# A change to a kernel

A Trainium2 kernel in raw Bass. Each change is traced through the code before it is run; then its result is given, and at the end why.

## The inputs

From the reference program:

~~~python
kernel_name = 'mk_dlrm_tower_d1_rec_r8_547c8e'
~~~

The reference program's inputs, by name, type and shape:

~~~text
r_bottom_output: float32 [512, 128]
ids: int32 [512, 26]
tbl_0: float32 [125000, 128]
tbl_1: float32 [1000, 128]
tbl_2: float32 [1000, 128]
tbl_3: float32 [12500, 128]
tbl_4: float32 [1000, 128]
tbl_5: float32 [12500, 128]
tbl_6: float32 [12500, 128]
tbl_7: float32 [12500, 128]
tbl_8: float32 [1250, 128]
tbl_9: float32 [12500, 128]
tbl_10: float32 [12500, 128]
tbl_11: float32 [12500, 128]
tbl_12: float32 [1250, 128]
tbl_13: float32 [1250, 128]
tbl_14: float32 [12500, 128]
tbl_15: float32 [1250, 128]
tbl_16: float32 [1000, 128]
tbl_17: float32 [1000, 128]
tbl_18: float32 [1000, 128]
tbl_19: float32 [1250, 128]
tbl_20: float32 [1000, 128]
tbl_21: float32 [1000, 128]
tbl_22: float32 [1250, 128]
tbl_23: float32 [1250, 128]
tbl_24: float32 [1000, 128]
tbl_25: float32 [1000, 128]
W_top1: float32 [479, 512]
b_top1: float32 [512]
W_top2: float32 [512, 256]
b_top2: float32 [256]
W_top3: float32 [256, 1]
~~~

## The kernel

This version passes the check below.

~~~python
from contextlib import ExitStack
import concourse.bass as bass
from concourse import mybir
F32 = mybir.dt.float32
F32R = mybir.dt.float32r
I32 = mybir.dt.int32
I16 = mybir.dt.int16
ALU = mybir.AluOpType
ACT = mybir.ActivationFunctionType
B = 512
D = 128
TABLES = 26
NF = TABLES + 1
LANES = 128
TILES = B // LANES
Q = 4
QP = 32
FP = 28
U = LANES // Q
LOOKED_UP = [1, 2, 4, 8, 16, 17, 12, 18, 20, 13, 21, 24, 15, 25]
LONG = [8, 12, 13, 15]
NL = len(LOOKED_UP)
GATHERED = [i for i in range(TABLES) if i not in LOOKED_UP]
NG = len(GATHERED)
SLOTS = [i + 1 for i in GATHERED + LOOKED_UP] + [0]
GROUP = 4
GROUPS = [range(a, min(a + GROUP, NG)) for a in range(0, NG, GROUP)]
TURNS = len(GROUPS)
KP = 125
KCS = (8, 10)
MAX_KC = max(KCS)
MAX_HALF = MAX_KC // 2
SPREAD = 112
DELTAS = NF // 2
ZG = 9
ZC = NF // ZG
ZK = ZG * DELTAS
H1, H2 = 512, 256
M1, M2 = H1 // 128, H2 // 128
UNIT = 16
UNITS = U // UNIT
STEPS = 4
STEP = U // STEPS
BANKS = 2
GPS = 3
TOP = 3
LOOK = 4
WARM_UP = 3
WARM_ON = 2
OH_RING = 4
PARTS = 2
PART = B // PARTS
HL_RING = 2
STORES = ((0, 1), (1, 2), (2, TILES))
RAW_RING = 4
FIRST = 4
FAR_RING = 3
def slot_of(j):
    return NG + j
def chunks(j):
    return KCS[1] if LOOKED_UP[j] in LONG else KCS[0]
def by_act(j):
    return LOOKED_UP[j] in LONG
def act_made(j):
    return sum(by_act(i) for i in range(j + 1))
def base_column(j):
    return 1 if LOOKED_UP[j] in LONG else 0
def work_order():
    order = []
    behind = {2: (0, 0), 3: (0, 1), 4: (0, 2), 6: (1, 0), 7: (1, 1), 9: (1, 2)}
    order += [("compare", 0, 0)]
    for j in range(NL - 2):
        order += [("compare", j + 1, 0), ("look", j, 0)]
        if j in behind:
            order.append(("turn", *behind[j]))
    order += [("compare", NL - 1, 0), ("part", NL - 2, 0), ("part", NL - 2, 1), ("part", NL - 1, 0), ("part", NL - 1, 1),
              ("turn", 2, 0), ("turn", 2, 1),
              ("gram", 0, 0), ("part", NL - 2, 2), ("gram", 0, 1), ("part", NL - 2, 3),
              ("gram", 0, 2), ("part", NL - 1, 2), ("turn", 2, 2), ("gram", 0, 3), ("part", NL - 1, 3),
              ("turn", 3, 0), ("bottom", 0, 0), ("bottom", 0, 1), ("gram", 1, 0), ("turn", 3, 1), ("bottom", 1, 0),
              ("gram", 1, 1), ("pairs", 0, 0), ("gram", 1, 2), ("l1", 0, 0), ("l1", 0, 1), ("gram", 1, 3),
              ("l1", 0, 2), ("l1", 0, 3), ("turn", 3, 2), ("bottom", 1, 1),
              ("gram", 2, 0), ("l2", 0, 0), ("gram", 2, 1), ("l2", 0, 1), ("pairs", 1, 0), ("bottom", 2, 0),
              ("gram", 2, 2), ("l1", 1, 0), ("l1", 1, 1), ("gram", 2, 3), ("l1", 1, 2), ("l1", 1, 3), ("bottom", 2, 1),
              ("gram", 3, 0), ("l2", 1, 0), ("gram", 3, 1), ("pairs", 2, 0), ("l2", 1, 1), ("l3", 0, 0),
              ("gram", 3, 2), ("l1", 2, 0), ("l1", 2, 1), ("gram", 3, 3), ("l1", 2, 2), ("l1", 2, 3),
              ("bottom", 3, 0), ("bottom", 3, 1), ("l2", 2, 0), ("l2", 2, 1), ("pairs", 3, 0), ("l3", 1, 0),
              ("l1", 3, 0), ("l1", 3, 1), ("l1", 3, 2), ("l1", 3, 3), ("l2", 3, 0), ("l2", 3, 1),
              ("l3", 2, 0), ("l3", 3, 0)]
    return order
ORDER = work_order()
USES = [s for s in ORDER if s[0] in ("turn", "pairs", "l2", "l3")]
def bank(step, i, part=0):
    return USES.index((step, i, part)) % BANKS
def gram_bank(t, unit):
    return (UNITS * t + unit) % GPS
def top_bank(n):
    return GPS + (n + 1) % TOP
def look_bank(j):
    return (j - NL + 2) % LOOK
def spread_bank(j):
    return LOOK + j if j < 2 else look_bank(j)
def part_bank(j, samples):
    return look_bank(j) + 2 * samples
def paired(j):
    return j % 2 == 1
def turn_count(t, g):
    return TURNS * t + g + 1
def tower(nc, bottom, ids, ids_t, ids_16, tables, w1, b1, w2, b2, w3, out):
    ctx = ExitStack()
    with ctx:
        def sb(name, shape, dt=F32):
            return ctx.enter_context(nc.sbuf_tensor(name, shape, dt))
        def sem(name):
            return ctx.enter_context(nc.semaphore(name))
        with (nc.sbuf_tensor("ids_b", [128, NL - FIRST, B], I16) as ids_b, nc.sbuf_tensor("far", [KP, FAR_RING, B], F32) as far,
              nc.sbuf_tensor("away", [KP, B], F32) as away, nc.sbuf_tensor("idt_h", [NL, B], I16) as idt_h,
              nc.sbuf_tensor("idt_i", [NL, B], I32) as idt_i, nc.sbuf_tensor("idt", [128, B], F32R) as idt,
              nc.sbuf_tensor("pick", [128, FIRST], F32R) as pick):
            pass
        gram = sb("gram", [128, 2, NF, U])
        pairs = sb("pairs", [128, NF - 1 + DELTAS, QP])
        zt = sb("zt", [ZK, 2, ZC, LANES])
        h1 = sb("h1", [128, 2, M1, LANES])
        h2 = sb("h2", [128, 2, M2, LANES])
        z = sb("z", [128, NF * DELTAS])
        y = sb("y", [1, B])
        ids_sb = sb("ids_sb", [128, TILES * TABLES], I32)
        bot = sb("bot", [128, B])
        rows = sb("rows", [128, TILES, NG, D])
        emb = sb("emb", [128, TILES, LANES, FP])
        raw = sb("raw", [KP, RAW_RING, MAX_KC * D])
        hi = sb("hi", [KP, HL_RING, MAX_KC * D], F32R)
        lo = sb("lo", [KP, HL_RING, MAX_KC * D], F32R)
        onehot = sb("onehot", [KP, OH_RING, MAX_HALF, B], F32R)
        row_i = sb("row_i", [KP, len(KCS)], I32)
        scrap = sb("scrap", [KP, 1])
        neg_row = sb("neg_row", [KP, len(KCS)])
        ident = sb("ident", [128, 128])
        w1z = sb("w1z", [ZK, ZC, H1])
        w1b = sb("w1b", [128, H1])
        w2_sb = sb("w2_sb", [128, M1, H2])
        w3_sb = sb("w3_sb", [128, M2])
        b1_sb = sb("b1_sb", [128, M1])
        b2_sb = sb("b2_sb", [128, M2])
        ring = ctx.enter_context(nc.psum_tensor("ring", [128, BANKS, 512], F32))
        acc = ctx.enter_context(nc.psum_tensor("acc", [128, GPS + TOP, 512], F32))
        ids_in = sem("ids_in")
        bot_in = sem("bot_in")
        w_in = sem("w_in")
        w1b_in = sem("w1b_in")
        first_raw_in = sem("first_raw_in")
        raw_in = [sem(f"raw_in{k}") for k in range(RAW_RING)]
        rows_in = [[sem(f"rows_in{t}_{g}") for g in range(TURNS)] for t in range(TILES)]
        out_done = sem("out_done")
        ident_set = sem("ident_set")
        ones_set = sem("ones_set")
        row_set = sem("row_set")
        row_ready = sem("row_ready")
        hi_ready = sem("hi_ready")
        lo_ready = sem("lo_ready")
        idb_in = [sem(f"idb_in{k}") for k in range((NL - FIRST) // 2)]
        idt_in = sem("idt_in")
        idt_zero = sem("idt_zero")
        idt_ready = sem("idt_ready")
        idt_stored = sem("idt_stored")
        pick_ready = sem("pick_ready")
        first_ready = sem("first_ready")
        ids_spread = sem("ids_spread")
        far_ready = sem("far_ready")
        away_ready = sem("away_ready")
        oh_dve = sem("oh_dve")
        oh_act = sem("oh_act")
        oh_used = sem("oh_used")
        part_done = sem("part_done")
        emb_part = sem("emb_part")
        turned = sem("turned")
        emb_look = sem("emb_look")
        emb_bot = sem("emb_bot")
        emb_turned = sem("emb_turned")
        gram_done = sem("gram_done")
        cut_act = sem("cut_act")
        cut_dve = sem("cut_dve")
        pairs_ready = sem("pairs_ready")
        z_ready = sem("z_ready")
        pairs_done = sem("pairs_done")
        zt_ready = sem("zt_ready")
        l1_done = sem("l1_done")
        h1_ready = sem("h1_ready")
        l2_done = sem("l2_done")
        h2_act = sem("h2_act")
        h2_dve = sem("h2_dve")
        l3_done = sem("l3_done")
        y_ready = sem("y_ready")
        block = ctx.enter_context(nc.Block())
        @block.sync
        def _(sp):
            def load_rows(j, c0, c1, landed):
                table = tables[LOOKED_UP[j]].rearrange("(p k) d -> p (k d)", k=chunks(j))
                for p0, p1 in ((0, SPREAD), (SPREAD, KP)):
                    sp.dma_start(raw[p0:p1, j % RAW_RING, c0 * D:c1 * D],
                                 table[p0:p1, c0 * D:c1 * D]).then_inc(landed, 16)
            def load_ids(k):
                sp.dma_start(ids_b[:, 2 * k:2 * k + 2, :].rearrange("p j b -> p (j b)"),
                             ids_16[FIRST + 2 * k:FIRST + 2 * k + 2, :].rearrange("j b -> (j b)").unsqueeze(0)
                             .broadcast_to([128, 2 * B])).then_inc(idb_in[k], 16)
            sp.dma_start(idt_i[:], ids_t).then_inc(idt_in, 16)
            load_rows(0, 0, chunks(0) // 2, first_raw_in)
            load_rows(0, chunks(0) // 2, chunks(0), raw_in[0])
            load_rows(1, 0, chunks(1), raw_in[1])
            load_rows(2, 0, chunks(2), raw_in[2])
            load_rows(3, 0, chunks(3), raw_in[3])
            sp.wait_ge(idt_stored, 16)
            load_ids(0)
            for j in range(RAW_RING, NL):
                sp.wait_ge(lo_ready, 2 * (j - RAW_RING + 1))
                load_rows(j, 0, chunks(j), raw_in[j % RAW_RING])
                if j % 2 and (j - 3) // 2 < len(idb_in):
                    load_ids((j - 3) // 2)
                if j == NL // 2 - 2:
                    sp.dma_start(bot[:], bottom).then_inc(bot_in, 16)
            sp.dma_start(w1b[:], w1[ZC * ZK:, :]).then_inc(w1b_in, 16)
            sp.dma_start(w1z[:], w1[0:ZC * ZK, :].rearrange("(c k) n -> k c n", c=ZC)).then_inc(w_in, 16)
            sp.dma_start(w2_sb[:], w2.rearrange("(c k) n -> k c n", c=M1)).then_inc(w_in, 16)
            sp.dma_start(w3_sb[:], w3).then_inc(w_in, 16)
            sp.dma_start(b1_sb[:], b1).then_inc(w_in, 16)
            sp.dma_start(b2_sb[:], b2).then_inc(w_in, 16)
            for a, b in STORES:
                sp.wait_ge(y_ready, b)
                sp.dma_start(out[a * LANES:b * LANES, :].rearrange("b o -> o b"),
                             y[:, a * LANES:b * LANES]).then_inc(out_done, 16)
            sp.wait_ge(out_done, 16 * len(STORES))
        @block.gpsimd
        def _(pool):
            for a, n in enumerate(KCS):
                nc.gpsimd.iota(row_i[:, a:a + 1], pattern=[[1, 1]], base=0, channel_multiplier=n).then_inc(row_set, 1)
            pool.wait_ge(ones_set, 1)
            nc.gpsimd.affine_select(out=ident[:], in_=ident[:], compare_op=ALU.is_equal, fill=0.0, base=0,
                                    pattern=[[-1, 128]], channel_multiplier=1).then_inc(ident_set, 1)
            pool.wait_ge(ids_in, 16)
            for t in range(TILES):
                for g, slots in enumerate(GROUPS):
                    for slot in slots:
                        table = GATHERED[slot]
                        col = t * TABLES + table
                        nc.gpsimd.indirect_dma_start(
                            out=rows[:, t, slot, :], out_offset=None, in_=tables[table],
                            in_offset=bass.IndirectOffsetOnAxis(ap=ids_sb[:, col:col + 1], axis=0),
                        ).then_inc(rows_in[t][g], 16)
        @block.scalar
        def _(act):
            def split(j, half=0):
                if j >= HL_RING:
                    act.wait_ge(oh_used, 2 * (j - HL_RING + 1))
                if j == 0:
                    each = chunks(0) // 2 * D
                    act.wait_ge(raw_in[0] if half else first_raw_in, 32)
                    part = slice(half * each, (half + 1) * each)
                    nc.scalar.copy(hi[:, 0, part], raw[:, 0, part]).then_inc(hi_ready, 1)
                    return
                act.wait_ge(raw_in[j % RAW_RING], 32 * (j // RAW_RING + 1))
                nc.scalar.copy(hi[:, j % HL_RING, 0:chunks(j) * D], raw[:, j % RAW_RING, 0:chunks(j) * D]
                               ).then_inc(hi_ready, 2)
            def difference(j):
                if j < FIRST:
                    act.wait_ge(ids_spread, j + 1)
                    of = acc[0:KP, spread_bank(j), :]
                else:
                    act.wait_ge(idb_in[(j - FIRST) // 2], 16)
                    of = ids_b[0:KP, j - FIRST, :]
                if j >= FAR_RING:
                    act.wait_ge(oh_dve, 2 * (j - FAR_RING + 1))
                c = base_column(j)
                nc.scalar.activation(far[:, j % FAR_RING, :], of, ACT.Identity,
                                     bias=neg_row[:, c:c + 1]).then_inc(far_ready, 1)
            act.dma_start(ids_sb[:], ids).then_inc(ids_in, 16)
            act.wait_ge(row_ready, 1)
            nc.scalar.activation(scrap[:], neg_row[:, 0:1], ACT.Abs)
            for step, t, part in ORDER:
                if step == "compare":
                    if t == 0:
                        difference(0)
                        act.wait_ge(idt_ready, 1)
                        act.dma_start(ids_16, idt_h[:]).then_inc(idt_stored, 16)
                        split(0, 0)
                        difference(1)
                        split(0, 1)
                    elif t < HL_RING:
                        split(t)
                    if by_act(t):
                        if act_made(t) > 1:
                            act.wait_ge(oh_act, act_made(t) - 1)
                        act.wait_ge(far_ready, t + 1)
                        nc.scalar.activation(away[:], far[:, t % FAR_RING, :], ACT.Abs).then_inc(away_ready, 1)
                        act.wait_ge(away_ready, act_made(t))
                        n = 2 * t
                        if n >= OH_RING:
                            act.wait_ge(oh_used, n - OH_RING + 1)
                        nc.scalar.activation(onehot[:, n % OH_RING, 0, :], away[:], ACT.Relu,
                                             bias=1.0, scale=-1.0).then_inc(oh_act, 1)
                    if 0 < t < NL - 1:
                        difference(t + 1)
                elif step == "look":
                    if t + HL_RING < NL:
                        split(t + HL_RING)
                    if paired(t):
                        first, b = slot_of(t - 1), look_bank(t - 1)
                        act.wait_ge(oh_used, 2 * (t + 1))
                        nc.scalar.copy(emb[:, :, :, first:first + 2],
                                       acc[:, b:b + 2, :].rearrange("d j (t p) -> d t p j", t=TILES)
                                       ).then_inc(emb_look, 2)
                    if t == NL // 2:
                        act.wait_ge(bot_in, 16)
                        nc.scalar.copy(emb[:, :, :, NF - 1].rearrange("d t (u q) -> d t q u", q=Q),
                                       bot[:].rearrange("d (t q u) -> d t q u", t=TILES, q=Q)).then_inc(emb_bot, 1)
                elif step == "part":
                    samples, half = divmod(part, 2)
                    if (t, half) == (NL - 1, 1):
                        first, b = slot_of(NL - 2), part_bank(NL - 2, samples)
                        act.wait_ge(part_done, samples + 1)
                        nc.scalar.copy(emb[:, samples * TILES // PARTS:(samples + 1) * TILES // PARTS, :, first:first + 2],
                                       acc[:, b:b + 2, 0:PART].rearrange("d j (t p) -> d t p j", p=LANES)
                                       ).then_inc(emb_part, 1)
                elif step == "turn":
                    act.wait_ge(turned, turn_count(t, part))
                    b = bank(step, t, part)
                    slots = GROUPS[part]
                    n = len(slots)
                    nc.scalar.copy(emb[:, t, :, slots[0]:slots[0] + n],
                                   ring[:, b, 0:n * LANES].rearrange("d (p f) -> d p f", f=n)
                                   ).then_inc(emb_turned, 1)
                elif step == "gram":
                    if part != STEPS // UNITS - 1:
                        continue
                    if t >= 2:
                        act.wait_ge(pairs_ready, 2 * (t - 1))
                    act.wait_ge(gram_done, t * UNITS + 1)
                    nc.scalar.copy(gram[:, t % 2, :, 0:UNIT].rearrange("p g u -> p u g"),
                                   acc[:, gram_bank(t, 0), 0:UNIT * NF].rearrange("p (u g) -> p u g", g=NF)
                                   ).then_inc(cut_act, 1)
                elif step == "pairs":
                    if t >= 2:
                        act.wait_ge(l1_done, 2 * (t - 1))
                    act.wait_ge(pairs_done, t + 1)
                    b = bank(step, t)
                    nc.scalar.copy(zt[:, t % 2, :, :], ring[0:ZK, b, 0:ZC * LANES].rearrange("k (c p) -> k c p", c=ZC)
                                   ).then_inc(zt_ready, 1)
                elif step == "l1":
                    if t == 0:
                        act.wait_ge(w_in, 16 * 5)
                    if t >= 2:
                        act.wait_ge(l2_done, M2 * (t - 1))
                    half, m = divmod(part, M1 // 2)
                    if m == 0:
                        continue
                    act.wait_ge(l1_done, 2 * t + half + 1)
                    for n in range(M1 // 2):
                        m = M1 // 2 * half + n
                        nc.scalar.activation(h1[:, t % 2, m, :], acc[:, top_bank(2 * t + half), n * LANES:(n + 1) * LANES],
                                             ACT.Relu, bias=b1_sb[:, m:m + 1]).then_inc(h1_ready, 1)
                elif step == "l2":
                    if t >= 2:
                        act.wait_ge(l3_done, t - 1)
                    if t == TILES - 1 and part == 1:
                        continue
                    b = bank(step, t, part)
                    act.wait_ge(l2_done, M2 * t + part + 1)
                    nc.scalar.activation(h2[:, t % 2, part, :], ring[:, b, 0:LANES], ACT.Relu,
                                         bias=b2_sb[:, part:part + 1]).then_inc(h2_act, 1)
                elif step == "l3":
                    b = bank(step, t)
                    act.wait_ge(l3_done, t + 1)
                    nc.scalar.copy(y[0:1, t * LANES:(t + 1) * LANES], ring[0:1, b, 0:LANES]).then_inc(y_ready, 1)
        @block.vector
        def _(dve):
            nc.vector.memset(ident[:], 1.0).then_inc(ones_set, 1)
            nc.vector.memset(idt[:].bitcast(F32), 0.0).then_inc(idt_zero, 1)
            dve.wait_ge(row_set, len(KCS))
            nc.vector.tensor_scalar(neg_row[:], row_i[:], -1.0, None, ALU.mult).then_inc(row_ready, 1)
            dve.wait_ge(ident_set, 1)
            nc.vector.tensor_copy(pick[:], ident[:, 0:FIRST]).then_inc(pick_ready, 1)
            dve.wait_ge(idt_in, 16)
            dve.wait_ge(idt_zero, 1)
            nc.vector.tensor_copy(idt[0:NL, :], idt_i[:]).then_inc(first_ready, 1)
            nc.vector.tensor_copy(idt_h[:], idt_i[:]).then_inc(idt_ready, 1)
            def rest(t, half):
                start, end = half * chunks(t) // 2 * D, (half + 1) * chunks(t) // 2 * D
                dve.wait_ge(hi_ready, 2 * t + half + 1)
                if t >= HL_RING:
                    dve.wait_ge(oh_used, 2 * (t - HL_RING + 1))
                nc.vector.tensor_tensor(lo[:, t % HL_RING, start:end], raw[:, t % RAW_RING, start:end],
                                        hi[:, t % HL_RING, start:end].bitcast(F32),
                                        ALU.subtract).then_inc(lo_ready, 1)
            for step, t, part in ORDER:
                if step == "compare":
                    dve.wait_ge(far_ready, t + 1)
                    for half in range(2):
                        n = 2 * t + half
                        if n >= OH_RING:
                            dve.wait_ge(oh_used, n - OH_RING + 1)
                        for k in range(1 if by_act(t) and half == 0 else 0, chunks(t) // 2):
                            c = half * chunks(t) // 2 + k
                            ins = nc.vector.tensor_scalar(onehot[:, n % OH_RING, k, :], far[:, t % FAR_RING, :], float(c),
                                                          None, ALU.is_equal)
                        ins.then_inc(oh_dve, 1)
                        rest(t, half)
                elif step == "gram":
                    if part != STEPS - 1:
                        continue
                    if t >= 2:
                        dve.wait_ge(pairs_ready, 2 * (t - 1))
                    dve.wait_ge(gram_done, t * UNITS + 2)
                    nc.vector.tensor_copy(gram[:, t % 2, :, UNIT:2 * UNIT].rearrange("p g u -> p u g"),
                                          acc[:, gram_bank(t, 1), 0:UNIT * NF].rearrange("p (u g) -> p u g", g=NF)
                                          ).then_inc(cut_dve, 1)
                    dve.wait_ge(cut_dve, t + 1)
                    dve.wait_ge(cut_act, t + 1)
                    if t:
                        dve.wait_ge(z_ready, t)
                    nc.vector.transpose(pairs[:, 0:NF - 1, :], gram[:, t % 2, 1:NF, :]).then_inc(pairs_ready, 1)
                    nc.vector.transpose(pairs[:, NF - 1:, :], gram[:, t % 2, 0:DELTAS, :]).then_inc(pairs_ready, 1)
                    dve.wait_ge(pairs_ready, 2 * (t + 1))
                    if t:
                        dve.wait_ge(pairs_done, t)
                    start = pairs[:, 0, 0:1]
                    picked = bass.AP(start.tensor, start.offset, [list(start.ap[0]), [QP + 1, NF], [QP, DELTAS]])
                    nc.vector.tensor_copy(z[:].rearrange("p (g e) -> p g e", g=NF), picked).then_inc(z_ready, 1)
                elif step == "l2" and (t, part) == (TILES - 1, 1):
                    dve.wait_ge(w_in, 16 * 5)
                    dve.wait_ge(l3_done, t - 1)
                    b = bank(step, t, 1)
                    dve.wait_ge(l2_done, M2 * t + 2)
                    nc.vector.tensor_scalar(h2[:, t % 2, 1, :], ring[:, b, 0:LANES],
                                            b2_sb[:, 1:2], 0.0, ALU.add, ALU.max).then_inc(h2_dve, 1)
        @block.tensor
        def _(pe):
            def wait_emptied(step, t, part=0):
                n = USES.index((step, t, part))
                if n < BANKS:
                    return
                was, i, g = USES[n - BANKS]
                if was == "turn":
                    pe.wait_ge(emb_turned, turn_count(i, g))
                elif was == "pairs":
                    pe.wait_ge(zt_ready, i + 1)
                elif was == "l2" and (i, g) == (TILES - 1, 1):
                    pe.wait_ge(h2_dve, 1)
                elif was == "l2":
                    pe.wait_ge(h2_act, M2 * i + g + 1)
                elif was == "l3":
                    pe.wait_ge(y_ready, i + 1)
            def warm(count):
                for n in range(count):
                    nc.tensor.matmul(acc[:, 0, 0:LANES], ident[:], ident[:], start=True, stop=True)
            pe.wait_ge(ident_set, 1)
            warm(WARM_UP)
            for step, t, part in ORDER:
                b = bank(step, t, part) if step in ("turn", "pairs", "l2", "l3") else None
                if step == "compare":
                    if t > 0:
                        continue
                    pe.wait_ge(pick_ready, 1)
                    pe.wait_ge(first_ready, 1)
                    for n in range(FIRST):
                        nc.tensor.matmul(acc[:, spread_bank(n), :], pick[:, n:n + 1].broadcast_to([128, 128]), idt[:],
                                         start=True, stop=True).then_inc(ids_spread, 1)
                    warm(WARM_ON)
                elif step == "look":
                    if t >= LOOK:
                        pe.wait_ge(emb_look, (t - LOOK) // 2 * 2 + 2)
                    for half in range(2):
                        n = 2 * t + half
                        pe.wait_ge(oh_dve, n + 1)
                        pe.wait_ge(hi_ready, n + 1)
                        for part_of in (hi, lo):
                            if part_of is lo:
                                pe.wait_ge(lo_ready, n + 1)
                            each = chunks(t) // 2
                            for i in range(each):
                                k = (i + 1) % each if half == 0 and by_act(t) else i
                                c = each * half + k
                                if part_of is hi and c == 0 and by_act(t):
                                    pe.wait_ge(oh_act, act_made(t))
                                mm = nc.tensor.matmul(acc[:, look_bank(t), :], part_of[:, t % HL_RING, c * D:(c + 1) * D],
                                                      onehot[:, n % OH_RING, k, :],
                                                      start=(half == 0 and i == 0 and part_of is hi),
                                                      stop=(half == 1 and i == each - 1 and part_of is lo))
                        mm.then_inc(oh_used, 1)
                elif step == "part":
                    samples, half = divmod(part, 2)
                    b = part_bank(t, samples)
                    if half == 0:
                        pe.wait_ge(emb_look, NL - 4 + 2 * samples)
                    n = 2 * t + half
                    if samples == 0:
                        pe.wait_ge(oh_dve, n + 1)
                        pe.wait_ge(hi_ready, n + 1)
                    each = chunks(t) // 2
                    for part_of in (hi, lo):
                        if samples == 0 and part_of is lo:
                            pe.wait_ge(lo_ready, n + 1)
                        for i in range(each):
                            k = (i + 1) % each if half == 0 and by_act(t) else i
                            c = each * half + k
                            if samples == 0 and part_of is hi and c == 0 and by_act(t):
                                pe.wait_ge(oh_act, act_made(t))
                            mm = nc.tensor.matmul(acc[:, b, 0:PART], part_of[:, t % HL_RING, c * D:(c + 1) * D],
                                                  onehot[:, n % OH_RING, k, samples * PART:(samples + 1) * PART],
                                                  start=(half == 0 and i == 0 and part_of is hi),
                                                  stop=(half == 1 and i == each - 1 and part_of is lo))
                    if (t, half) == (NL - 1, 1):
                        mm.then_inc(part_done, 1)
                elif step == "turn":
                    wait_emptied(step, t, part)
                    slots = GROUPS[part]
                    pe.wait_ge(rows_in[t][part], 16 * len(slots))
                    turn = ring[:, b, 0:len(slots) * LANES].rearrange("d (p f) -> d p f", f=len(slots))
                    for n, slot in enumerate(slots):
                        mm = nc.tensor.transpose(turn[:, :, n], rows[:, t, slot, :],
                                                 ident[:])
                    mm.then_inc(turned, 1)
                elif step == "gram":
                    unit, rest = divmod(part, STEPS // UNITS)
                    if part == 0:
                        if t == 0:
                            pe.wait_ge(emb_bot, 1)
                        pe.wait_ge(emb_part, 1 if t < TILES // PARTS else 2)
                        pe.wait_ge(emb_turned, turn_count(t, TURNS - 1))
                    n = UNITS * t + unit
                    if n == GPS - 1 and rest == 0:
                        pe.wait_ge(emb_part, 2)
                    if n >= GPS and rest == 0:
                        i, half = divmod(n - GPS, UNITS)
                        pe.wait_ge(cut_dve if half else cut_act, i + 1)
                    for k in range(rest * STEP, (rest + 1) * STEP):
                        for q in range(Q):
                            one = emb[:, t, Q * (UNIT * unit + k) + q, 0:NF]
                            mm = nc.tensor.matmul(acc[QP * q:QP * q + NF, gram_bank(t, unit), k * NF:(k + 1) * NF],
                                                  one, one, start=True, stop=True)
                    if rest == STEPS // UNITS - 1:
                        mm.then_inc(gram_done, 1)
                elif step == "pairs":
                    wait_emptied(step, t)
                    pe.wait_ge(z_ready, t + 1)
                    for c in range(ZC):
                        mm = nc.tensor.transpose(ring[0:ZK, b, c * LANES:(c + 1) * LANES],
                                                 z[:, c * ZK:(c + 1) * ZK], ident[:])
                    mm.then_inc(pairs_done, 1)
                elif step == "bottom":
                    n = 2 * t + part
                    if n == 0:
                        pe.wait_ge(w1b_in, 16)
                    if n == 2:
                        pe.wait_ge(emb_part, 2)
                    if n >= TOP:
                        pe.wait_ge(h1_ready, M1 // 2 * (n - TOP + 1))
                    for m in range(M1 // 2):
                        c = M1 // 2 * part + m
                        nc.tensor.matmul(acc[:, top_bank(n), m * LANES:(m + 1) * LANES], w1b[:, c * 128:(c + 1) * 128],
                                         bot[:, t * LANES:(t + 1) * LANES], start=(m == 0), stop=False)
                elif step == "l1":
                    half, m = divmod(part, M1 // 2)
                    if part == 0:
                        pe.wait_ge(zt_ready, t + 1)
                    if t == 0 and part == 0:
                        pe.wait_ge(w_in, 16 * 5)
                    for c in range(ZC):
                        mm = nc.tensor.matmul(acc[:, top_bank(2 * t + half), m * LANES:(m + 1) * LANES],
                                              w1z[:, c, part * 128:(part + 1) * 128], zt[:, t % 2, c, :],
                                              start=False, stop=(m == M1 // 2 - 1 and c == ZC - 1))
                    if part % 2:
                        mm.then_inc(l1_done, 1)
                elif step == "l2":
                    wait_emptied(step, t, part)
                    for k in range(M1):
                        if part == 0:
                            pe.wait_ge(h1_ready, M1 * t + k + 1)
                        mm = nc.tensor.matmul(ring[:, b, 0:LANES], w2_sb[:, k, part * 128:(part + 1) * 128],
                                              h1[:, t % 2, k, :], start=(k == 0), stop=(k == M1 - 1))
                    mm.then_inc(l2_done, 1)
                elif step == "l3":
                    wait_emptied(step, t)
                    for k in range(M2):
                        if t == TILES - 1 and k == 1:
                            pe.wait_ge(h2_dve, 1)
                        else:
                            pe.wait_ge(h2_act, M2 * t + k + 1)
                        mm = nc.tensor.matmul(ring[0:1, b, 0:LANES], w3_sb[:, k:k + 1], h2[:, t % 2, k, :],
                                              start=(k == 0), stop=(k == M2 - 1))
                    mm.then_inc(l3_done, 1)
def pair_rows():
    rows = []
    for g in range(NF):
        for delta in range(1, DELTAS + 1):
            i, j = sorted((SLOTS[g], SLOTS[(g + delta) % NF]))
            rows.append(i * (2 * NF - i - 1) // 2 + j - i - 1)
    return rows
def kernel(**inputs):
    import numpy as np
    import concourse.bacc as bacc
    from concourse.bass_utils import run_bass_kernel_spmd
    nc = bacc.Bacc("TRN2", target_bir_lowering=False, num_devices=1)
    arrays = {}
    def given(name, array):
        array = np.ascontiguousarray(array)
        arrays[name] = array
        return nc.dram_tensor(name, array.shape, mybir.dt.from_np(array.dtype), kind="ExternalInput").ap()
    w1 = np.asarray(inputs["W_top1"])
    order = pair_rows() + list(range(NF * DELTAS, w1.shape[0]))
    ids = np.asarray(inputs["ids"]).reshape(TILES, Q, U, TABLES).transpose(0, 2, 1, 3).reshape(TILES, LANES, TABLES)
    bottom_d = given("bottom_t", np.asarray(inputs["r_bottom_output"]).T)
    ids_d = given("ids", ids.transpose(1, 0, 2).reshape(LANES, TILES * TABLES))
    ids_t_d = given("ids_t", ids.reshape(B, TABLES).T[LOOKED_UP])
    ids_16_d = nc.dram_tensor("ids_16", (NL, B), I16, kind="Internal").ap()
    tables_d = [given(f"tbl_{i}", inputs[f"tbl_{i}"]) for i in range(TABLES)]
    w1_d = given("w1", w1[order])
    b1_d = given("b1", np.asarray(inputs["b_top1"]).reshape(M1, 128).T)
    w2_d = given("w2", inputs["W_top2"])
    b2_d = given("b2", np.asarray(inputs["b_top2"]).reshape(M2, 128).T)
    w3_d = given("w3", np.asarray(inputs["W_top3"]).reshape(M2, 128).T)
    out_d = nc.dram_tensor("out", (B, 1), F32, kind="ExternalOutput").ap()
    tower(nc, bottom_d, ids_d, ids_t_d, ids_16_d, tables_d, w1_d, b1_d, w2_d, b2_d, w3_d, out_d)
    return run_bass_kernel_spmd(nc, [arrays], core_ids=[0]).results[0]["out"]
~~~

## The check

Each version is built for the chip and then run in the instruction-level simulator with its race detector on. The run must end, and the outputs must be finite and agree with the reference within bounds. A version can fail by a data race, a semaphore race, a deadlock, NaN or inf, wrong values, a read of memory that it has not written, or a refusal by the build. The simulator fills memory that was never written with NaN and refuses most reads of bytes that still belong to an earlier tile. The race detector takes semaphore waits and drains, with what follows from them, as order. Queue order serves between TensorE's matmuls and transposes, except in the row-tile case below; on another engine it does not order a compute instruction's write after an earlier compute instruction's read, whatever the distance. It also counts as data races, when nothing orders them, two engines on one PSUM bank and 32-partition quadrant, reads included; two matmuls from different row tiles of one tiling mode into one bank and quadrant; and two Pool instructions in which different Q7 cores both read or both write the same 16 partitions, the cores being counted from each operand's start partition. A wait on an engine's compute instruction covers its earlier compute instructions. Most reads of SBUF or PSUM bytes last written under another tensor's name are refused, padding included.

## Change 1, to the kernel above

~~~diff
--- before.py
+++ after.py
@@ -48,8 +48,6 @@
 WARM_UP = 3
 WARM_ON = 2
 OH_RING = 4
-PARTS = 2
-PART = B // PARTS
 HL_RING = 2
 STORES = ((0, 1), (1, 2), (2, TILES))
 RAW_RING = 4
@@ -69,17 +67,17 @@
     order = []
     behind = {2: (0, 0), 3: (0, 1), 4: (0, 2), 6: (1, 0), 7: (1, 1), 9: (1, 2)}
     order += [("compare", 0, 0)]
-    for j in range(NL - 2):
-        order += [("compare", j + 1, 0), ("look", j, 0)]
+    for j in range(NL):
+        if j + 1 < NL:
+            order.append(("compare", j + 1, 0))
+        order.append(("look", j, 0))
         if j in behind:
             order.append(("turn", *behind[j]))
-    order += [("compare", NL - 1, 0), ("part", NL - 2, 0), ("part", NL - 2, 1), ("part", NL - 1, 0), ("part", NL - 1, 1),
-              ("turn", 2, 0), ("turn", 2, 1),
-              ("gram", 0, 0), ("part", NL - 2, 2), ("gram", 0, 1), ("part", NL - 2, 3),
-              ("gram", 0, 2), ("part", NL - 1, 2), ("turn", 2, 2), ("gram", 0, 3), ("part", NL - 1, 3),
-              ("turn", 3, 0), ("bottom", 0, 0), ("bottom", 0, 1), ("gram", 1, 0), ("turn", 3, 1), ("bottom", 1, 0),
+    order += [("turn", 2, 0), ("turn", 2, 1), ("turn", 2, 2), ("bottom", 0, 0), ("bottom", 0, 1), ("turn", 3, 0),
+              ("gram", 0, 0), ("gram", 0, 1), ("bottom", 1, 0), ("gram", 0, 2), ("turn", 3, 1), ("gram", 0, 3),
+              ("turn", 3, 2), ("gram", 1, 0),
               ("gram", 1, 1), ("pairs", 0, 0), ("gram", 1, 2), ("l1", 0, 0), ("l1", 0, 1), ("gram", 1, 3),
-              ("l1", 0, 2), ("l1", 0, 3), ("turn", 3, 2), ("bottom", 1, 1),
+              ("l1", 0, 2), ("l1", 0, 3), ("bottom", 1, 1),
               ("gram", 2, 0), ("l2", 0, 0), ("gram", 2, 1), ("l2", 0, 1), ("pairs", 1, 0), ("bottom", 2, 0),
               ("gram", 2, 2), ("l1", 1, 0), ("l1", 1, 1), ("gram", 2, 3), ("l1", 1, 2), ("l1", 1, 3), ("bottom", 2, 1),
               ("gram", 3, 0), ("l2", 1, 0), ("gram", 3, 1), ("pairs", 2, 0), ("l2", 1, 1), ("l3", 0, 0),
@@ -100,8 +98,6 @@
     return (j - NL + 2) % LOOK
 def spread_bank(j):
     return LOOK + j if j < 2 else look_bank(j)
-def part_bank(j, samples):
-    return look_bank(j) + 2 * samples
 def paired(j):
     return j % 2 == 1
 def turn_count(t, g):
@@ -172,8 +168,6 @@
         oh_dve = sem("oh_dve")
         oh_act = sem("oh_act")
         oh_used = sem("oh_used")
-        part_done = sem("part_done")
-        emb_part = sem("emb_part")
         turned = sem("turned")
         emb_look = sem("emb_look")
         emb_bot = sem("emb_bot")
@@ -313,14 +307,6 @@
                         act.wait_ge(bot_in, 16)
                         nc.scalar.copy(emb[:, :, :, NF - 1].rearrange("d t (u q) -> d t q u", q=Q),
                                        bot[:].rearrange("d (t q u) -> d t q u", t=TILES, q=Q)).then_inc(emb_bot, 1)
-                elif step == "part":
-                    samples, half = divmod(part, 2)
-                    if (t, half) == (NL - 1, 1):
-                        first, b = slot_of(NL - 2), part_bank(NL - 2, samples)
-                        act.wait_ge(part_done, samples + 1)
-                        nc.scalar.copy(emb[:, samples * TILES // PARTS:(samples + 1) * TILES // PARTS, :, first:first + 2],
-                                       acc[:, b:b + 2, 0:PART].rearrange("d j (t p) -> d t p j", p=LANES)
-                                       ).then_inc(emb_part, 1)
                 elif step == "turn":
                     act.wait_ge(turned, turn_count(t, part))
                     b = bank(step, t, part)
@@ -486,30 +472,6 @@
                                                       start=(half == 0 and i == 0 and part_of is hi),
                                                       stop=(half == 1 and i == each - 1 and part_of is lo))
                         mm.then_inc(oh_used, 1)
-                elif step == "part":
-                    samples, half = divmod(part, 2)
-                    b = part_bank(t, samples)
-                    if half == 0:
-                        pe.wait_ge(emb_look, NL - 4 + 2 * samples)
-                    n = 2 * t + half
-                    if samples == 0:
-                        pe.wait_ge(oh_dve, n + 1)
-                        pe.wait_ge(hi_ready, n + 1)
-                    each = chunks(t) // 2
-                    for part_of in (hi, lo):
-                        if samples == 0 and part_of is lo:
-                            pe.wait_ge(lo_ready, n + 1)
-                        for i in range(each):
-                            k = (i + 1) % each if half == 0 and by_act(t) else i
-                            c = each * half + k
-                            if samples == 0 and part_of is hi and c == 0 and by_act(t):
-                                pe.wait_ge(oh_act, act_made(t))
-                            mm = nc.tensor.matmul(acc[:, b, 0:PART], part_of[:, t % HL_RING, c * D:(c + 1) * D],
-                                                  onehot[:, n % OH_RING, k, samples * PART:(samples + 1) * PART],
-                                                  start=(half == 0 and i == 0 and part_of is hi),
-                                                  stop=(half == 1 and i == each - 1 and part_of is lo))
-                    if (t, half) == (NL - 1, 1):
-                        mm.then_inc(part_done, 1)
                 elif step == "turn":
                     wait_emptied(step, t, part)
                     slots = GROUPS[part]
@@ -524,11 +486,10 @@
                     if part == 0:
                         if t == 0:
                             pe.wait_ge(emb_bot, 1)
-                        pe.wait_ge(emb_part, 1 if t < TILES // PARTS else 2)
+                        if t == 0:
+                            pe.wait_ge(emb_look, NL)
                         pe.wait_ge(emb_turned, turn_count(t, TURNS - 1))
                     n = UNITS * t + unit
-                    if n == GPS - 1 and rest == 0:
-                        pe.wait_ge(emb_part, 2)
                     if n >= GPS and rest == 0:
                         i, half = divmod(n - GPS, UNITS)
                         pe.wait_ge(cut_dve if half else cut_act, i + 1)
@@ -550,8 +511,7 @@
                     n = 2 * t + part
                     if n == 0:
                         pe.wait_ge(w1b_in, 16)
-                    if n == 2:
-                        pe.wait_ge(emb_part, 2)
+                        pe.wait_ge(emb_look, NL - 2)
                     if n >= TOP:
                         pe.wait_ge(h1_ready, M1 // 2 * (n - TOP + 1))
                     for m in range(M1 // 2):
~~~

### Trace

1. The diff, in order.
 - Constants: `PARTS` and `PART` go.
 - `work_order`: the look loop now runs over all NL=14 lookups. The "part" steps go. Turns 2 and 3, bottoms (0,0), (0,1), (1,0) and gram 0 are reordered, and turn (3,2) moves ahead of gram 1.
 - `part_bank` goes, and so do the semaphores `part_done` and `emb_part`.
 - ACT: the "part" copy of slots 24 and 25 goes.
 - PE: the "part" matmuls go. Gram waits `emb_look >= NL` at t=0 instead of `emb_part`, and the `n == GPS - 1` wait goes. Bottom waits `emb_look >= NL - 2` at n=0 instead of `emb_part >= 2` at n=2.

2. Names. `PARTS`, `PART`, `part_bank`, `part_done` and `emb_part` occur only in the removed lines. Nothing left refers to them, and no tensor changes size.

3. The order around the lookups. The loop gives C0, C1 L0, C2 L1 and so on, then C13 L12, L13. Before, it ended C12 L11, C13, parts. Each compare still precedes its look by one. Turns follow looks 2, 3, 4, 6, 7 and 9 as before, then come (2,0), (2,1), (2,2), (3,0), (3,1), (3,2). `turn_count` therefore runs 1 to 12 in issue order, which `emb_turned` needs.

4. Look banks: `(j - 12) % 4` equals j%4. Look 0 uses bank 0, look 6 bank 2, look 12 bank 0 and look 13 bank 1. For t=12 and t=13, PE waits `emb_look` (t-4)//2*2+2 = 10. That is the copy made at look 9, which read banks 0 and 1. Overwriting them is ordered.

5. Can looks 12 and 13 stall?
 - Look 12 needs `oh_dve` 25 and 26, `hi_ready` 25 and 26, `lo_ready` 25 and 26, and `oh_act` >= act_made(12) = 4 (j = 3, 6, 9, 12).
 - split(12) runs in ACT's look 10 and waits `oh_used` 22. split(13) runs in look 11 and waits 24.
 - DVE compare 13 has n=26 and 27, waits `oh_used` 23 and 24, and `rest` waits 24. PE's looks 0 to 11 give 24.
 - ACT compare 12 waits `oh_used` 21, given by the first half of look 10.
 Every supplier stands earlier in ORDER, so there is no cycle here.

6. ACT at look 12 does nothing, since no split is left and 12 is even. At look 13, `paired(13)` gives first = slot_of(12) = 24 and b = 0, and it waits `oh_used >= 28`. Looks 0 to 13 each give 2, so 28 is reached exactly. The copy covers emb slots 24 and 25 for all four t from banks 0 and 1, with the shapes of the earlier pairs. `emb_look` totals 7*2 = 14 = NL, so gram's wait is reachable. Only ACT increments it, so no other producer can meet the wait.

7. Do the grams overwrite a bank still being read? `gram_bank` is 0 for gram 0 unit 0, 1 for unit 1, 2 for gram 1 unit 0, and 0 for n=3. Banks 0 and 1 are last read by the look 13 copy, which `emb_look` 14 covers. Bank 2 was read by the look 11 copy, at 12, earlier on the same semaphore. The removed n=2 wait is covered by the t=0 wait. n=3 waits `cut_act` 1 and n=4 waits `cut_dve` 1, and both cuts stand earlier in ORDER.

8. Top banks: n=0 is bank 4, n=1 bank 5, n=2 bank 3, n=3 bank 4. Banks 4 and 5 held the spread rows 0 and 1, read by difference(0) and difference(1) on ACT. Bank 3 held look 11 and spread 3. `emb_look >= 12` at n=0 comes from an ACT instruction after all of these reads. Bottom (1,0) follows that wait on PE. Bottom (1,1) waits `h1_ready` 2, set in l1 (0,1), earlier in ORDER.

9. Bottom now precedes gram (0,0), which held the `emb_bot` wait. Does PE read `bot` before its DMA lands? `w1b_in` is not `bot`'s own semaphore, and the Trainium skill's DMA page says two DMAs on one queue are not ordered at completion. But ACT waits `bot_in` 16 at look 7, and the ACT copy taking `emb_look` to 12 comes at look 11. PE's `pe.wait_ge(emb_look, NL - 2)` therefore implies that `bot` has landed.

10. Accumulation. Bottom m=0 uses start=True, which clears the bank's bits. m=1 has start=False and overwrites its cleared columns, and l1 then adds. By the Trainium skill's PSUM page, another start in that bank could spoil this. Between bottoms (0,0), (0,1), (1,0) and their l1 steps, PE starts groups only in gram banks 0 to 2 and in ring. The sums survive.

11. Ring uses. USES is T00..T32 at 0 to 11, P0 at 12, l2(0,0) at 13, l2(0,1) at 14, P1 at 15. Before, P0 was 11 and T32 was 12. P0 now waits T31 (`emb_turned` 11), l2(0,0) waits T32 (12), and l2(0,1) waits P0 (`zt_ready` 1). `bank` and `wait_emptied` both derive from USES, so they agree. From 13 on the indices match the old ones.

12. What gram reads. Slots 0 to 11 are covered by `emb_turned` 3, 6, 9, 12 for t = 0 to 3. Slots 12 to 25 are covered by `emb_look` 14, and slot 26 by `emb_bot`. Waiting only at t=0 suffices, because the copies fill all t and PE issues in order. Before gram 3, T32 now stands well ahead.

13. Overlaid memory. The released tensors (ids_b 10240 B, far 6144, away 2048, idt_h, idt_i, idt, pick) may share bytes with gram 6912 B, pairs 4992, zt 3072, h1, h2, z and y. Is a write there ordered after the old reads, given that ACT and DVE queue order does not count?
 - ACT's first gram write waits `gram_done` 1. PE gives that after `emb_look` 14, which covers every ACT read of ids_b, far and away, and every `idb_in` wait.
 - DVE's own reads of far end at compare 13. PE's look 13 waits `oh_dve` 28 and `lo_ready` 28 before any gram, and DVE writes gram and pairs only after `gram_done` 2.
 - PE's reads of idt and pick precede `gram_done` in PE order.
 - The store from idt_h is covered through `idt_stored`, SP's load_ids, `idb_in` and ACT.
 - zt, z, h1, h2 and y follow these.
 The removed `emb_part` chain is replaced for each reader.

14. Unwritten bytes. The cut reads all 128 partitions of 432 columns, while gram writes 27 rows per quadrant. Rows 27 to 31 hold finite lookup data from full-bank looks on banks 0, 1 and 2, under the same tensor `acc`. The z picks take only columns below 27.

15. Engine cycles in the new tail. PE's order is T20, T21, T22, bottoms, T30, gram 0. ACT follows the same ORDER, each ACT step waits on PE steps at or before it, and PE waits only on earlier ACT or DVE steps. Pairs 0 waits `z_ready` 1 from gram (0,3). SP and Pool wait on nothing the change delays.

16. Weighing. No fault was found. The riskiest new access is bottom (0,0) reading `bot` and writing bank 4 ahead of the gram waits, closed by `pe.wait_ge(emb_look, NL - 2)`. Next is gram 0 writing bank 0, closed by `pe.wait_ge(emb_look, NL)`. The forecast is that this version should pass.

Verdict before the run: it passes the check (chance of passing: 94 in 100).

### Result

The version passed the check.

## Why change 1 passed

A near version failed with a data race:

~~~text
PsumBankConflict: PSUM bank conflict (core 0): Activation READ(ring) and the earlier PE WRITE(ring) both use PSUM bank 1, partitions 0-31, and nothing orders them: the earlier instruction is PE instruction #578 and engine Activation is only synchronized with PE instructions through #574.
Prior Instruction I-1504 :  PE Matmult out=[dt.float32@ring_set+515:[[1024, 128], [4, 128]]] in=[dt.float32@ident_set:[[128, 128], [1, 128]], dt.float32@rows_set+6016:[[6144, 128], [1, 128]]] start_tensor_calc=True stop_tensor_calc=True is_transpose=True tile_size=(128, 128) tile_position=(0, 0)  update:S[turned]++1
[cut]
~~~

From that version to this one:

~~~diff
--- before.py
+++ after.py
@@ -78,5 +78,5 @@
               ("turn", 3, 2), ("gram", 1, 0),
               ("gram", 1, 1), ("pairs", 0, 0), ("gram", 1, 2), ("l1", 0, 0), ("l1", 0, 1), ("gram", 1, 3),
-              ("l1", 0, 2), ("l1", 0, 3), ("turn", 3, 2), ("bottom", 1, 1),
+              ("l1", 0, 2), ("l1", 0, 3), ("bottom", 1, 1),
               ("gram", 2, 0), ("l2", 0, 0), ("gram", 2, 1), ("l2", 0, 1), ("pairs", 1, 0), ("bottom", 2, 0),
               ("gram", 2, 2), ("l1", 1, 0), ("l1", 1, 1), ("gram", 2, 3), ("l1", 1, 2), ("l1", 1, 3), ("bottom", 2, 1),
~~~

The easiest place to break was the `work_order` hunk, because each turn is matched by a count. PE adds one to `turned` per turn, while ACT waits `turned >= turn_count(t, part)`. That works only if every turn stands once and in count order. Here the counts run 1 to 12.

The near version still had a second `("turn", 3, 2)` after `("l1", 0, 3)`. Its wait, `act.wait_ge(turned, turn_count(t, part))`, again asks for 12, which PE's first pass over that turn already supplied. The repeat's increment to 13 is awaited by nothing. `USES.index` also returns the first entry, so the repeat uses ring bank 1 again.

The message fits: `ring_set+515` is bank 1, n = 3, and `rows_set+6016` is t = 3, slot 11. ACT was synchronized through #574, likely the last matmul of l1 (0,3), and the four transposes end at #578. The ACT read is likely the repeat's copy. The rule comes from the message and the stated check: two engines on one bank and quadrant need an order.

The waits replacing `emb_part` also hold. `emb_look` 12 precedes bottom (0,0) and covers ACT's reads of banks 3 to 5 and `bot_in`. `emb_look` 14 precedes gram 0 and covers the last copy from banks 0 and 1.

On a chip. No chip run of this version is shown, and a pass in the simulator leaves that open.

The trace in hindsight. The forecast was right. Steps 3 and 11 decided the point the near run tests: each turn stands once, counts 1 to 12, and USES has T32 at 11, then P0 at 12. Steps 8 and 9 closed the early bottoms.

Step 10 is false in "PE starts groups only in gram banks 0 to 2 and in ring". Bottom (0,1) starts bank 5 and bottom (1,0) bank 3 before l1 (0,0); bottoms (1,1) and (2,0) start banks 4 and 5 before l1 (1,0). None hits an open sum's bank.

Step 5 is false in "Every supplier stands earlier in ORDER": the `oh_used` 22 and 24 that split(12) and split(13) await come from PE's looks 10 and 11, the same entries of ORDER in which ACT waits. PE's look does not need those splits, so there is still no cycle.

Step 15 is false in "PE waits only on earlier ACT or DVE steps": it also waits `w1b_in`, `w_in` and `rows_in`. "SP and Pool wait on nothing the change delays" overlooks SP's `y_ready` waits, whose producers follow the reordered steps.

The pass settles the doubts over overlay, stale rows and cycles in the simulator.

To carry over. When a hand-written step list is reordered and its waits are derived from step coordinates, check that each moved step was also removed from its old place, since a repeat's wait is already met and `index` returns the first entry's bank.
